# A change to a kernel

A Trainium2 kernel in raw Bass. Each change is traced through the code before it is run; then its result is given, and at the end why.

## The inputs

From the reference program:

~~~python
kernel_name = 'mk_perceiver_d4_seqx_r4_54b6b7'
~~~

The reference program's inputs, by name, type and shape:

~~~text
x: float32 [1, 128, 256]
ctx_1024: float32 [1, 12544, 256]
_lenS2: int32 [1]
mask_1x1xSxS2_if1: int32 [1, 1, 128, 12544]
L0_xattn_Wq: float32 [256, 256]
L0_xattn_Wk: float32 [256, 256]
L0_xattn_Wv: float32 [256, 256]
L0_xattn_gru_wi: float32 [768, 256]
L0_xattn_gru_wh: float32 [768, 256]
L0_xattn_gru_bi: float32 [768]
L0_xattn_gru_bh: float32 [768]
L0_xattn_slot_norm_w: float32 [256]
L0_xattn_input_norm_w: float32 [256]
L0_attn_qK: float32 [256, 256]
L0_attn_qV: float32 [256, 256]
L0_attn_kK: float32 [256, 256]
L0_attn_kV: float32 [256, 256]
L0_attn_vK: float32 [256, 256]
L0_attn_vV: float32 [256, 256]
L0_attn_pK: float32 [256, 256]
L0_attn_pV: float32 [256, 256]
L0_attn_fK: float32 [1024, 256]
L0_attn_fV: float32 [1024, 256]
L0_ffn_w_gate: float32 [768, 256]
L0_ffn_w_up: float32 [768, 256]
L0_ffn_w_down: float32 [256, 768]
L1_xattn_W: float32 [256, 256]
L1_xattn_b: float32 [256]
L1_attn_Wqkv: float32 [768, 256]
L1_attn_bqkv: float32 [768]
L1_attn_Wo: float32 [256, 256]
L1_attn_bo: float32 [256]
L1_ffn_Wg: float32 [256, 16]
L1_ffn_w1: float32 [16, 256, 1024]
L1_ffn_w2: float32 [16, 1024, 256]
L2_xattn_w_q: float32 [256, 256]
L2_xattn_w_k: float32 [256, 256]
L2_xattn_w_v: float32 [256, 256]
L2_xattn_w_o: float32 [256, 256]
L2_attn_Wq: float32 [256, 256]
L2_attn_Wk: float32 [256, 256]
L2_attn_Wv: float32 [256, 256]
L2_attn_Wb: float32 [256, 4]
L2_attn_conv_w_q: float32 [256, 4]
L2_attn_conv_w_k: float32 [256, 4]
L2_attn_conv_w_v: float32 [256, 4]
L2_attn_fir_short_w: float32 [4, 64, 5]
L2_attn_fir_long_w: float32 [4, 64, 64]
L2_attn_mlp_w1: float32 [272, 256]
L2_attn_mlp_b1: float32 [256]
L2_attn_mlp_w2: float32 [256, 4]
L2_attn_mlp_b2: float32 [4]
L2_attn_logit_temp: float32 [1]
L2_attn_conv_res_logit: float32 [4]
L2_attn_rms_w: float32 [64]
L2_attn_Wo: float32 [256, 256]
L2_ffn_wqkv: float32 [2, 256, 1536]
L2_ffn_q_scale: float32 [2, 64]
L2_ffn_k_scale: float32 [2, 64]
L2_ffn_wo: float32 [2, 512, 256]
L2_ffn_ln_g: float32 [2, 256]
L2_ffn_ln_b: float32 [2, 256]
L2_ffn_w1: float32 [2, 256, 1364]
L2_ffn_b1: float32 [2, 1364]
L2_ffn_w2: float32 [2, 682, 256]
L2_ffn_b2: float32 [2, 256]
L3_attn_Wq: float32 [256, 1024]
L3_attn_bq: float32 [1024]
L3_attn_Wkv: float32 [256, 256]
L3_attn_bkv: float32 [256]
L3_attn_Wo: float32 [1024, 256]
L3_ffn_t_emb: float32 [4, 256]
L3_ffn_sw1: float32 [256, 512]
L3_ffn_sb1: float32 [512]
L3_ffn_sw3: float32 [256, 512]
L3_ffn_sb3: float32 [512]
L3_ffn_sw2: float32 [512, 256]
L3_ffn_sb2: float32 [256]
L3_ffn_w1: float32 [8, 256, 256]
L3_ffn_b1: float32 [8, 256]
L3_ffn_w2: float32 [8, 256, 256]
L3_ffn_b2: float32 [8, 256]
~~~

## The kernel

This version passes the check below. Parts that the changes do not touch are left out, as marked.

~~~python
# ... lines 1 to 3 stand in the diff
from concourse import mybir
ALU = mybir.AluOpType
ACT = mybir.ActivationFunctionType
F32 = mybir.dt.float32
BF16 = mybir.dt.bfloat16
I32 = mybir.dt.int32
X_AXIS = mybir.AxisListType.X
PSUM_BANK = 512
P = 128
D = 256
DC = D // P
CTX = 12544
TILE = 7
GROUP = TILE * P
GROUPS = CTX // GROUP
KEYS_A = PSUM_BANK
KEYS_B = GROUP - KEYS_A
LN_EPS = 1e-5
MASKED = -1e30
ROUND = 12582912.0
class Stage:
    def __init__(self, nc, name):
        self.nc, self.name, self.sems = nc, name, {}
    def __enter__(self):
        self.mem = ExitStack()
        return self
    def sb(self, name, shape, dt=F32):
        return self.mem.enter_context(self.nc.sbuf_tensor(f"{self.name}_{name}", shape, dt))
    def psum(self, name, banks=1):
        return self.mem.enter_context(self.nc.psum_tensor(f"{self.name}_{name}", [P, banks * PSUM_BANK], F32))
    def __call__(self, name):
        if name not in self.sems:
            self.sems[name] = self.nc.alloc_semaphore(name=f"{self.name}_{name}")
        return self.sems[name]
    def __exit__(self, kind, *_):
        if kind is None:
            self.nc.clear_and_free_semaphores(list(self.sems.values()))
            self.nc.all_engine_barrier()
        self.mem.close()
def parts_of(buf, spec):
    at, parts = 0, {}
    for name, n in spec:
        parts[name] = buf[:, at:at + n]
        at += n
    return parts
class Weights:
    def __init__(self, nc, T, region):
        self.T, self.region = T, region
        self.arrived = {n: nc.alloc_semaphore(name=f"arrived_{n}") for n in HOMES}
    def buf(self, name):
        spec, at = HOMES[name]
        return self.region[:, at:at + sum(n for _, n in spec)]
    def parts(self, name):
        return parts_of(self.buf(name), HOMES[name][0])
    def fetch(self, eng, name):
        eng.dma_start(self.buf(name), self.T[f"w_{name}"]).then_inc(self.arrived[name], 16)
    def wait(self, eng, name):
        eng.wait_ge(self.arrived[name], 16)
def linked(eng, sem):
    count = [0]
    def link(ins):
        count[0] += 1
        ins.then_inc(sem, 1)
        eng.wait_ge(sem, count[0])
    return link
def await_count(eng, sem, count):
    if not (isinstance(count, int) and count <= 0):
        eng.wait_ge(sem, count)
def chunks(ap, n):
    return ap.rearrange("p (c n) -> p c n", n=n)
def spread(ap, n):
    return ap.unsqueeze(2).to_broadcast([ap.shape[0], ap.shape[1], n])
def repeat(ap, n):
    return ap.unsqueeze(1).to_broadcast([ap.shape[0], n, ap.shape[1]])
def product(pe, out, pairs):
    for i, (lhs, rhs) in enumerate(pairs):
        last = pe.matmul(out, lhs, rhs, start=i == 0, stop=i == len(pairs) - 1)
    return last
def transposes(pe, out, src, ident, n):
    for c in range(n):
        last = pe.transpose(out[:, c, :], src[:, c * P:(c + 1) * P], ident)
# ... lines 85 to 87 left out
def norm_vector(dve, link, st, tag, x, out, bufs, eps=LN_EPS):
# ... lines 89 to 99 left out
def softmax_vector(dve, link, st, tag, src, e, small, scale, mask=None):
    heads, n = e.shape[1], e.shape[2]
    if mask is not None:
        link(dve.scalar_tensor_tensor(out=e, in0=src, scalar=scale, in1=repeat(mask, heads),
                                      op0=ALU.mult, op1=ALU.add))
        src = e
    link(dve.tensor_reduce(small[:, 0, :], src, X_AXIS, ALU.max))
    dve.tensor_tensor(e, src, spread(small[:, 0, :], n), ALU.subtract).then_inc(st(f"{tag}_shifted"), 1)
    dve.wait_ge(st(f"{tag}_exp"), 1)
    link(dve.tensor_reduce(small[:, 1, :], e, X_AXIS, ALU.add))
# ... lines 110 to 125 left out
def stage_context(nc, K, T, name="load"):
    with Stage(nc, name) as st:
# ... lines 128 to 132 left out
        with nc.Block() as block:
            @block.sync
            def _(sp):
                def load(i, b, first=False):
                    group, tile = (i * 2 + b, i * (2 * TILE) + b * TILE) if first else \
                        (sp.snap(i * 2 + b), sp.snap(i * (2 * TILE) + b * TILE))
                    if not first:
# ... lines 140 to 143 left out
                load(0, 0, first=True)
                load(0, 1, first=True)
# ... lines 146 to 150 left out
            def _(act):
                def squares(i, b, first=False):
                    act.wait_ge(st(f"rows_in{b}"), i * 16 + 16)
                    if not first:
# ... lines 155 to 159 left out
                squares(0, 0, first=True)
                squares(0, 1, first=True)
# ... lines 162 to 167 left out
            def _(dve):
                def squares(i, b, first=False):
                    dve.wait_ge(st(f"rows_in{b}"), i * 16 + 16)
                    some = bass.ds(i * (2 * TILE) + b * TILE + HALF, TILE - HALF)
                    if not first:
# ... lines 173 to 175 left out
                    dve.tensor_reduce(ms[:, some], square_d[:, :], X_AXIS, ALU.add).then_inc(st("ms_d"), 1)
                squares(0, 0, first=True)
# ... lines 178 to 188 left out
def stage_slots(nc, K, T):
    with Stage(nc, "slots") as st:
# ... lines 191 to 225 left out
        with nc.Block() as block:
# ... lines 227 to 310 left out
            def _(dve):
# ... lines 312 to 314 left out
                def maxima(n):
                    g, b, a = n % GROUPS, n % 2, n % HELD
                    dve.wait_ge(st("scored"), n + 1)
                    dve.tensor_reduce(top[:, a], sc[b], X_AXIS, ALU.max).then_inc(st("top"), 1)
# ... lines 319 to 385 left out
        last = pe.transpose(out[:, h, :], e[:, h, :], ident)
# ... lines 387 to 391 left out
def stage_pattention(nc, K, T):
    with Stage(nc, "patt") as st:
# ... lines 394 to 417 left out
        t_of = {n: mm[:, 512 * i:512 * i + D].rearrange("p (c k) -> p c k", k=P) for i, n in enumerate("kqvp")}
# ... lines 419 to 544 left out
def stage_quantised(nc, K, T):
    with Stage(nc, "quant") as st:
# ... lines 547 to 570 left out
        for src, dst in ((up_n, upT), (gate_n, gateT)):
            for c in range(DC):
                for o in range(0, QC, 3):
                    lots.append(([src[:, o + j, c * P:(c + 1) * P] for j in range(3)], dst[:, c, o * P:(o + 3) * P]))
        for i in range(QC):
            lots.append(([down_n[:, o, i * P:(i + 1) * P] for o in range(DC)], downT[:, i, :]))
        with nc.Block() as block:
# ... lines 578 to 592 left out
            def _(pe):
                pe.wait_ge(st("weights_q"), 1)
                for n, (srcs, _) in enumerate(lots):
                    if n >= 2:
                        pe.wait_ge(st("lot_copied"), n - 1)
                    for j, src in enumerate(srcs):
                        last = pe.transpose(tr4[n % 2][:, j * P:(j + 1) * P], src, K.ident)
# ... lines 600 to 613 left out
            def _(dve):
                link = linked(dve, st("vector_step"))
                def quantise(n, x, src, signal):
                    dve.tensor_reduce(small[:, 0:1], src, X_AXIS, ALU.max, apply_absolute_value=True).then_inc(st("row_max"), 1)
# ... lines 618 to 620 left out
                    link(dve.tensor_scalar(x, src, small[:, 3:4], ROUND, ALU.mult, ALU.add))
# ... lines 622 to 626 left out
                link(dve.tensor_reduce(bmax[:, :], blocks, X_AXIS, ALU.max, apply_absolute_value=True))
# ... lines 628 to 633 left out
                for n, (srcs, dst) in enumerate(lots):
# ... lines 635 to 654 left out
class CtxAttention:
    def __init__(self, st, K, T, scale, qT, pad=None, load_rows=False):
        self.load_rows = load_rows
        self.st, self.K, self.T, self.scale, self.qT, self.pad = st, K, T, scale, qT, pad
# ... lines 659 to 669 left out
        st = self.st
# ... lines 671 to 681 left out
        st, K = self.st, self.K
# ... lines 683 to 716 left out
    def scalar(self, act):
        st = self.st
        def exponentials(g):
# ... lines 720 to 723 left out
            src = self.sc[g % 2] if self.pad is None else self.e[:, g % 2]
            act.activation(self.e[:, g % 2], src, ACT.Exp, bias=run[:, 1:2], scale=self.scale if self.pad is None else 1.0,
# ... lines 726 to 737 left out
    def vector(self, dve):
        st, acc = self.st, self.acc
        link = linked(dve, st("flash_step"))
        limit = -1.0 if self.pad is not None else -self.scale
        def maximum(g):
            new, old = self.run[:, g % 4], self.run[:, (g - 1) % 4]
            dve.wait_ge(st("scored"), g + 1)
            src = self.sc[g % 2]
            if self.pad is not None:
# ... lines 747 to 750 left out
                link(dve.scalar_tensor_tensor(out=self.e[:, g % 2], in0=src, scalar=self.scale, in1=self.e[:, g % 2],
                                              op0=ALU.mult, op1=ALU.add))
                link(dve.tensor_scalar(start, start, float(GROUP), None, ALU.subtract))
                src = self.e[:, g % 2]
            if g == 0:
                link(dve.memset(new[:, 2:3], 0.0))
                link(dve.tensor_reduce(new[:, 0:1], src, X_AXIS, ALU.max))
            else:
                link(dve.tensor_reduce(new[:, 5:6], src, X_AXIS, ALU.max))
# ... lines 760 to 992 left out
def stage_experts(nc, K, T):
    with Stage(nc, "moe") as st:
# ... lines 995 to 1027 left out
        with nc.Block() as block:
# ... lines 1029 to 1112 left out
            def _(dve):
# ... lines 1114 to 1120 left out
                link(dve.tensor_reduce(small[:, 0:1], mm2[:, 0:EXPERTS], X_AXIS, ALU.max))
# ... lines 1122 to 1125 left out
                link(dve.tensor_reduce(small[:, 3:4], g[:, :], X_AXIS, ALU.max))
# ... lines 1127 to 1132 left out
                link(dve.tensor_reduce(small[:, 4:5], seen[:, :], X_AXIS, ALU.add))
# ... lines 1134 to 1164 left out
SETS = 4
# ... lines 1166 to 1171 left out
class Ring:
    def __init__(self, st):
        self.st, self.place, self.count = st, {}, {"act": 0, "dve": 0}
# ... lines 1175 to 1188 left out
    def projected_in(self, u):
# ... lines 1190 to 1192 left out
        kind, p = ("keys", "values")[s // 2], 2 * (s % 2)
        return (kind, g + 1, p), (kind, g + 1, p + 1)
    def add(self, item, user):
        self.count[user] += 1
        self.place[item] = len(self.users)
        self.users.append((user, self.count[user]))
# ... lines 1199 to 1206 left out
    def await_emptied(self, eng, n):
        user, count = self.users[n]
        eng.wait_ge(self.st(f"emptied_{user}"), count)
# ... lines 1210 to 1213 left out
def stage_cross_heads(nc, K, T):
    with Stage(nc, "cross") as st:
# ... lines 1216 to 1236 left out
        marks = st.sb("marks", [P, 2 * SETS])
# ... lines 1238 to 1261 left out
        with nc.Block() as block:
# ... lines 1263 to 1283 left out
            def _(pe):
# ... lines 1285 to 1292 left out
                def project(item):
                    kind, g, p = item
                    ring.await_free(pe, item)
                    pe.wait_ge(st(f"ctxT_in{g % 2}"), 16 * (g // 2) + 16)
                    if kind == "keys":
# ... lines 1298 to 1376 left out
            def _(act):
                norm_scalar(act, st, "ln", lnb)
                def store(item):
                    if ring.user(item) == "act":
                        src, dst = (stored_keys if item[0] == "keys" else stored_values)(item)
                        ring.await_filled(act, item)
                        act.copy(dst, src).then_inc(st("emptied_act"), 1)
# ... lines 1384 to 1418 left out
            def _(dve):
# ... lines 1420 to 1432 left out
                def store(item):
                    if ring.user(item) == "dve":
                        src, dst = (stored_keys if item[0] == "keys" else stored_values)(item)
                        ring.await_filled(dve, item)
                        dve.tensor_copy(dst, src).then_inc(st("emptied_dve"), 1)
                def copy(u, t):
                    item = ("turn", u, t)
                    if ring.user(item) == "dve":
                        ring.await_filled(dve, item)
                        if u >= 2:
                            dve.wait_ge(st("attended"), u - 1)
                        dve.tensor_copy(eT[:, u % 2, t], bank(item)).then_inc(st("emptied_dve"), 1)
                def maxima(u, half):
                    g, s = u // SETS, u % SETS
                    if s == 0 and half == 0:
                        dve.wait_ge(st("mask"), g + 1)
                    if u >= 2 and half == 0:
                        ring.await_filled(dve, ("turn", u - 2, TILE - 1))
                    for j in range(SETS):
                        n = masked_before(u, half, j)
                        hd = s * SETS + j
                        if half == 0:
                            so_far, now = top[:, g % 2, hd:hd + 1], half_max[:, u % 2, j:j + 1]
                        else:
                            so_far, now = half_max[:, u % 2, j:j + 1], top[:, 1 - g % 2, hd:hd + 1]
                            dve.wait_ge(st("masked"), n - SETS + 1)
                        dve.memset(marks[:, SETS * half + j:SETS * half + j + 1], 0.0)
                        dve.wait_ge(st("scored"), n + 1)
                        dve.tensor_tensor_reduce(s_buf[:, u % 2, j, half_keys(half)], scores(j), mask[:, g % 2, half_keys(half)], 1.0, so_far,
                                                 ALU.add, ALU.max, now).then_inc(st("masked"), 1)
                def shifts(u):
                    g, s = u // SETS, u % SETS
                    heads = slice(s * SETS, (s + 1) * SETS)
                    dve.wait_ge(st("masked"), 2 * SETS * (u + 1))
                    if u >= 2:
                        dve.wait_ge(st("exp"), SETS * (u - 1))
                    dve.tensor_scalar(shift[:, u % 2], top[:, 1 - g % 2, heads], -SCALE, None, ALU.mult).then_inc(st("shift"), 1)
                    if s == SETS - 1:
                        if g:
                            dve.wait_ge(st("decay"), g)
                        dve.tensor_tensor(fell[:, :], top[:, g % 2], top[:, 1 - g % 2], ALU.subtract).then_inc(st("fell"), 1)
                def add(g):
                    item = ("decay", g)
                    ring.await_filled(dve, item)
                    dve.tensor_tensor(acc[:, :], acc[:, :], bank(item), ALU.mult).then_inc(st("emptied_dve"), 1)
                    ring.await_item(dve, item)
                    dve.wait_ge(st("attended"), SETS * (g + 1))
                    dve.tensor_tensor(acc[:, :], acc[:, :], attended[:, :], ALU.add).then_inc(st("added"), 1)
                    dve.wait_ge(st("added"), g + 1)
                for p in range(KEY_PIECES):
                    store(("keys", 0, p))
                for u in range(STEPS + 2):
                    if u < STEPS:
                        maxima(u, 0)
                    if 0 <= u - 1 < STEPS:
                        for t in range(TILE):
                            copy(u - 1, t)
                    if u < STEPS:
                        maxima(u, 1)
                        shifts(u)
                    if u >= SETS and u % SETS == 1:
                        add(u // SETS - 1)
                    for item in ring.projected_in(u):
                        if item[0] == "values" and item[1] >= 2:
                            dve.wait_ge(st("attended"), SETS * (item[1] - 1))
                        store(item)
                dve.wait_ge(st("acc_mm"), 1)
                heads = sc[:, 0:PSUM_BANK].rearrange("p (h r) -> p h r", r=COLS)
                link(dve.reciprocal(rsum[:, :], heads[:, :, HEAD16]))
                dve.tensor_tensor(o[:, :].rearrange("p (h d) -> p h d", d=HEAD16), heads[:, :, 0:HEAD16], spread(rsum[:, :], HEAD16),
                                  ALU.mult).then_inc(st("o"), 1)
                dve.wait_ge(st("oT_mm"), 1)
                dve.tensor_copy(oT[:, :], two(sc[:, PSUM_BANK:PSUM_BANK + D])).then_inc(st("oT"), 1)
                residual_vector(dve, st, K.x, sc[:, 2 * PSUM_BANK:2 * PSUM_BANK + D], "y_mm")
HEADS4, HEAD64 = 4, 64
CONV, SHORT, LONG = 4, 5, 64
LEVELS = 7
FLOOR = 0.08
GATE_IN = 16
DELTA_SPEC = [("wq", DC * D), ("wk", DC * D), ("wv", DC * D), ("wb", DC * HEADS4), ("conv", 3 * DC * CONV),
# ... lines 1513 to 1518 stand in the diff
        wqkv = [chunks(W[n], D) for n in ("wq", "wk", "wv")]
        wb, w1, w2, wo = chunks(W["wb"], HEADS4), chunks(W["w1"], D), chunks(W["w2"], 4), chunks(W["wo"], D)
        conv = W["conv"].rearrange("p (a c k) -> p a c k", a=3, c=DC)
        taps_short, taps_long = chunks(W["short"], SHORT), chunks(W["long"], LONG)
        join, joinT = chunks(W["join"], P), chunks(W["joinT"], P)
        PAD = LONG - 1
        h = st.sb("h", [P, D])
        hT = st.sb("hT", [P, DC, P])
        raw = st.sb("raw", [P, 3, DC, CONV - 1 + P])
        act_in = st.sb("act_in", [P, 3, DC, P])
# ... lines 1529 to 1534 stand in the diff
        zz = st.sb("zz", [P, 4, HEADS4, HEAD64])
        kb = st.sb("kb", [P, D])
        vb = st.sb("vb", [P, D])
        T3 = st.sb("T3", [P, 3, DC, P])
        beta = st.sb("beta", [P, HEADS4])
        norms = st.sb("norms", [P, 3, 8])
        A = st.sb("A", [P, 2, HEADS4, P])
        E = st.sb("E", [P, HEADS4, P])
        inv = st.sb("inv", [P, 2, HEADS4, P])
        EI = st.sb("EI", [P, HEADS4, P])
        attnT = st.sb("attnT", [P, HEADS4, P])
        u = st.sb("u", [P, D])
        stats = st.sb("stats", [P, HEADS4, 4, 4])
        mean = st.sb("mean", [P, 4, HEADS4])
        var = st.sb("var", [P, 4, HEADS4])
        msq = st.sb("msq", [P, 4, HEADS4])
        statsT = st.sb("statsT", [GATE_IN, HEADS4, P])
        gateT = st.sb("gateT", [P, DC, HEADS4 * P])
        probs = st.sb("probs", [P, HEADS4, 4])
        small = st.sb("small", [P, 2, HEADS4])
        temp = st.sb("temp", [P, 8])
        res = st.sb("res", [P, HEADS4])
        marks = st.sb("marks", [P, 4])
        o = st.sb("o", [P, D])
        oo = st.sb("oo", [P, D])
        oT = st.sb("oT", [P, DC, P])
        lnb = norm_buffers(st, "ln")
        b = [st.psum(f"bank{i}", 1) for i in range(8)]
        def two(ap):
            return ap.rearrange("p (c k) -> p c k", k=P)
        heads_of = lambda ap: ap.rearrange("p (h d) -> p h d", d=HEAD64)
        with nc.Block() as block:
            @block.sync
            def _(sp):
                K.local.fetch(sp, 0)
            @block.tensor
            def _(pe):
                pe.wait_ge(st("ln_done"), 1)
                transposes(pe, two(b[0][:, 0:D]), h, K.ident, DC).then_inc(st("hT_mm"), 1)
                K.weights.wait(pe, "delta")
                pe.wait_ge(st("hT"), 1)
                for a in range(3):
                    for c in range(DC):
                        last = product(pe, b[1 + a][:, c * P:(c + 1) * P], [(wqkv[a][:, k, c * P:(c + 1) * P], hT[:, k]) for k in range(DC)])
                last.then_inc(st("qkv_mm"), 1)
                product(pe, b[0][:, D:D + HEADS4], [(hT[:, k], wb[:, k]) for k in range(DC)]).then_inc(st("beta_mm"), 1)
                pe.wait_ge(st("silu"), 1)
                for a in range(2):
                    for c in range(DC):
                        last = pe.transpose(b[4][:, (a * DC + c) * P:(a * DC + c + 1) * P], qkvT[:, a, c], K.ident)
                for c in range(DC):
                    last = pe.transpose(b[5][:, c * P:(c + 1) * P], vT[:, c, PAD:], K.ident)
                last.then_inc(st("rows_mm"), 1)
                pe.wait_ge(st("unit"), 1)
                for c in range(DC):
                    for a, src in ((0, qk[:, 0]), (1, qk[:, 1])):
                        pe.transpose(b[6][:, (a * DC + c) * P:(a * DC + c + 1) * P], src[:, c * P:(c + 1) * P], K.ident)
                    last = pe.transpose(b[7][:, c * P:(c + 1) * P], kb[:, c * P:(c + 1) * P], K.ident)
                last.then_inc(st("T3_mm"), 1)
                pe.wait_ge(st("T3"), 1)
                qT, kT, kbT = T3[:, 0], T3[:, 1], T3[:, 2]
                for hd in range(HEADS4):
                    rows = slice(HEAD64 * (hd % 2), HEAD64 * (hd % 2) + HEAD64)
                    at, c = slice(hd * P, (hd + 1) * P), hd // 2
                    out = (b[1], b[2], b[3]) if hd % 2 == 0 else (b[0], b[4], b[5])
                    pe.matmul(out[0][:, at], kbT[rows, c], kT[rows, c], start=True, stop=True)
                    pe.matmul(out[1][:, at], kT[rows, c], kbT[rows, c], start=True, stop=True)
                    last = pe.matmul(out[2][:, at], kT[rows, c], qT[rows, c], start=True, stop=True)
                last.then_inc(st("A_mm"), 1)
                for n in range(1, LEVELS):
                    pe.wait_ge(st("E"), n)
# ... lines 1606 to 1611 stand in the diff
                        last = pe.matmul(b[6][:, hd * P:(hd + 1) * P], EI[:, hd], inv[:, 1, hd], start=True, stop=True)
                    last.then_inc(st("IEI_mm"), 1)
                pe.wait_ge(st("inv"), LEVELS)
                for hd in range(HEADS4):
                    last = pe.matmul(b[7][:, hd * HEAD64:(hd + 1) * HEAD64], inv[:, 1, hd], vb[:, hd * HEAD64:(hd + 1) * HEAD64], start=True, stop=True)
                last.then_inc(st("u_mm"), 1)
                pe.wait_ge(st("u"), 1)
# ... lines 1619 to 1629 stand in the diff
                last.then_inc(st("statsT_mm"), 1)
                pe.wait_ge(st("statsT"), 1)
                for c in range(DC):
                    cols = slice(c * P, (c + 1) * P)
                    last = product(pe, b[c][:, :].rearrange("p (h k) -> p h k", k=P),
                                   [(w1[:, k, cols], hT[:, k].unsqueeze(1).to_broadcast([P, HEADS4, P])) for k in range(DC)]
                                   + [(W["w1s"][0:GATE_IN, cols], statsT[:, :])])
                last.then_inc(st("gate_mm"), 1)
                pe.wait_ge(st("gateT"), 1)
                for hd in range(HEADS4):
                    last = product(pe, b[2][:, hd * 4:hd * 4 + 4], [(gateT[:, c, hd * P:(hd + 1) * P], w2[:, c]) for c in range(DC)])
                last.then_inc(st("logits_mm"), 1)
                pe.wait_ge(st("o"), 1)
                transposes(pe, two(b[3][:, 0:D]), o, K.ident, DC).then_inc(st("oT_mm"), 1)
                pe.wait_ge(st("oT"), 1)
                product(pe, b[3][:, D:2 * D], [(oT[:, c], wo[:, c]) for c in range(DC)]).then_inc(st("y_mm"), 1)
            @block.scalar
            def _(act):
# ... lines 1648 to 1654 stand in the diff
                act.activation(res[:, :], W["res"], ACT.Sigmoid).then_inc(st("res"), 1)
                link(act.activation(temp[:, 0:1], W["temp"], ACT.Abs))
                link(act.activation(temp[:, 1:2], temp[:, 0:1], ACT.Exp, scale=-1.0))
                act.activation(temp[:, 2:3], temp[:, 1:2], ACT.Ln, bias=1.0).then_inc(st("log"), 1)
                act.wait_ge(st("sumsq"), 1)
                act.activation(norms[:, 1, :], norms[:, 0, :], ACT.Sqrt).then_inc(st("lengths"), 1)
                act.wait_ge(st("msq"), 1)
                act.activation(stats[:, :, :, 3].rearrange("p h a -> p a h"), msq[:, :], ACT.Sqrt, scale=float(HEAD64)).then_inc(st("l2"), 1)
                act.wait_ge(st("gate_mm"), 1)
                for c in range(DC):
                    last = act.activation(gateT[:, c], b[c][:, :], ACT.Gelu, bias=W["b1"][:, c:c + 1])
                last.then_inc(st("gateT"), 1)
                softmax_scalar(act, st, "mix", probs[:, :], 1.0)
                act.wait_ge(st("o_msq"), 1)
                act.activation(norms[:, 1, 0:4], norms[:, 0, 0:4], ACT.Sqrt).then_inc(st("o_rms"), 1)
            @block.gpsimd
            def _(pool):
                pool.memset(raw[:, :, :, 0:CONV - 1], 0.0).then_inc(st("raw_zero"), 1)
                pool.memset(vT[:, :, 0:PAD], 0.0).then_inc(st("v_zero"), 1)
            @block.vector
            def _(dve):
                link = linked(dve, st("vector_step"))
                norm_vector(dve, link, st, "ln", K.x, h[:, :], lnb)
                dve.wait_ge(st("hT_mm"), 1)
                dve.tensor_copy(hT[:, :], two(b[0][:, 0:D])).then_inc(st("hT"), 1)
                dve.wait_ge(st("qkv_mm"), 1)
                K.weights.wait(dve, "delta")
                dve.wait_ge(st("raw_zero"), 1)
# ... lines 1683 to 1701 stand in the diff
                sq = zz[:, 0:2].rearrange("p a h d -> p (a h) d")
                qk_h = qk[:, :].rearrange("p a (h d) -> p (a h) d", d=HEAD64)
                link(dve.tensor_tensor(sq, qk_h, qk_h, ALU.mult))
                link(dve.tensor_reduce(norms[:, 0, :], sq, X_AXIS, ALU.add))
                link(dve.tensor_scalar(norms[:, 0, :], norms[:, 0, :], 1e-12, None, ALU.add))
                dve.memset(marks[:, 1:2], 0.0).then_inc(st("sumsq"), 1)
                dve.wait_ge(st("lengths"), 1)
                link(dve.reciprocal(norms[:, 2, :], norms[:, 1, :]))
                link(dve.tensor_tensor(qk_h, qk_h, spread(norms[:, 2, :], HEAD64), ALU.mult))
# ... lines 1711 to 1719 stand in the diff
                    link(dve.tensor_copy(A[:, 0, odd::2], two(src[0][:, :])[:, odd::2]))
                    link(dve.tensor_copy(A[:, 1, odd::2], two(src[1][:, :])[:, odd::2]))
                    link(dve.tensor_tensor(attnT[:, odd::2], two(src[2][:, :])[:, odd::2], repeat(W["upper"], 2), ALU.mult))
                link(dve.tensor_tensor(inv[:, 0], A[:, 0], repeat(join[:, 0], HEADS4), ALU.mult))
                link(dve.tensor_tensor(inv[:, 1], A[:, 1], repeat(joinT[:, 0], HEADS4), ALU.mult))
                link(dve.tensor_tensor(inv[:, 0], ident4, inv[:, 0], ALU.subtract))
                dve.tensor_tensor(inv[:, 1], ident4, inv[:, 1], ALU.subtract).then_inc(st("inv"), 1)
# ... lines 1727 to 1763 stand in the diff
                dve.tensor_copy(statsT[:, :], b[5][0:GATE_IN, :].rearrange("p (h k) -> p h k", k=P)).then_inc(st("statsT"), 1)
                dve.wait_ge(st("log"), 1)
                link(dve.tensor_scalar(temp[:, 3:4], W["temp"], 0.0, None, ALU.max))
                link(dve.tensor_tensor(temp[:, 4:5], temp[:, 3:4], temp[:, 2:3], ALU.add))
                link(dve.tensor_scalar(temp[:, 4:5], temp[:, 4:5], 1e-6, None, ALU.add))
                link(dve.reciprocal(temp[:, 5:6], temp[:, 4:5]))
                dve.wait_ge(st("logits_mm"), 1)
                flat = probs[:, :].rearrange("p h k -> p (h k)")
                link(dve.tensor_tensor(flat, b[2][:, 0:16], W["b2"], ALU.add))
                link(dve.tensor_scalar(flat, flat, temp[:, 5:6], None, ALU.mult))
                softmax_vector(dve, link, st, "mix", probs[:, :], probs[:, :], small[:, :, :], 1.0)
                link(dve.tensor_scalar(flat, flat, 1.0 - 2 * FLOOR, None, ALU.mult))
                link(dve.tensor_scalar(probs[:, :, 0:2], probs[:, :, 0:2], FLOOR, None, ALU.add))
                dve.wait_ge(st("res"), 1)
                link(dve.tensor_tensor(probs[:, :, 0], probs[:, :, 0], res[:, :], ALU.add))
                for a in range(4):
                    link(dve.tensor_tensor(zz[:, a], z[:, a], spread(probs[:, :, a], HEAD64), ALU.mult))
                link(dve.tensor_tensor(zz[:, 0:2], zz[:, 0:2], zz[:, 2:4], ALU.add))
                link(dve.tensor_tensor(heads_of(o[:, :]), zz[:, 0], zz[:, 1], ALU.add))
                link(dve.tensor_tensor(oo[:, :], o[:, :], o[:, :], ALU.mult))
                link(dve.tensor_reduce(norms[:, 0, 0:4], heads_of(oo[:, :]), X_AXIS, ALU.add))
                dve.tensor_scalar(norms[:, 0, 0:4], norms[:, 0, 0:4], 1.0 / HEAD64, 1e-5, ALU.mult, ALU.add).then_inc(st("o_msq"), 1)
                dve.wait_ge(st("o_rms"), 1)
                link(dve.reciprocal(norms[:, 2, 0:4], norms[:, 1, 0:4]))
                link(dve.tensor_tensor(heads_of(o[:, :]), heads_of(o[:, :]), spread(norms[:, 2, 0:4], HEAD64), ALU.mult))
                dve.tensor_tensor(o[:, :], o[:, :], W["rms_w"], ALU.mult).then_inc(st("o"), 1)
                dve.wait_ge(st("oT_mm"), 1)
                dve.tensor_copy(oT[:, :], two(b[3][:, 0:D])).then_inc(st("oT"), 1)
                residual_vector(dve, st, K.x, b[3][:, D:2 * D], "y_mm")
LAYERS, HEADS8 = 2, 8
INNER = HEADS8 * HEAD64
IC = INNER // P
HID = int(D * 4 * 2 / 3)
HC = -(-HID // P)
HPAD = HC * P
LOCAL_SPEC = [("wqkv", DC * 3 * INNER), ("wo", IC * D), ("w1", DC * 2 * HPAD), ("w2", HC * D), ("b1", 2 * HC),
              ("ln_g", D), ("ln_b", D), ("b2", D), ("qs", HEAD64), ("ks", HEAD64)]
ROTARY_SPEC = [("cq", HEAD64), ("sq", HEAD64), ("ck", HEAD64), ("sk", HEAD64), ("shift", P)]
LOCAL_SCALE = 8.0
class LocalWeights:
    def __init__(self, nc, T, rotary, layers):
        self.T, self.rotary, self.layers = T, rotary, layers
        self.arrived = [nc.alloc_semaphore(name=f"arrived_local{n}") for n in range(LAYERS)]
    def fetch(self, eng, n):
        if n == 0:
            eng.dma_start(self.rotary, self.T["w_rotary"]).then_inc(self.arrived[0], 16)
        eng.dma_start(self.layers[:, n], self.T["w_local"][n]).then_inc(self.arrived[n], 16)
    def wait(self, eng, n):
        eng.wait_ge(self.arrived[n], 16 if n else 32)
def stage_local(nc, K, T):
    with Stage(nc, "local") as st:
        R = parts_of(K.local.rotary, ROTARY_SPEC)
        layers = [parts_of(K.local.layers[:, n], LOCAL_SPEC) for n in range(LAYERS)]
        layers = [(W, chunks(W["wqkv"], 3 * INNER), chunks(W["wo"], D), chunks(W["w1"], 2 * HPAD), chunks(W["w2"], D)) for W in layers]
        x = st.sb("x", [P, D])
        hT = st.sb("hT", [P, DC, P])
        v = st.sb("v", [P, INNER])
        qk = st.sb("qk", [P, 2, HEADS8, HEAD64])
        turned = st.sb("turned", [P, 2, HEADS8, HEAD64])
        norms = st.sb("norms", [P, 3, 16])
        table = st.sb("table", [P, 4, HEAD64])
        qkT = st.sb("qkT", [P, 2, IC, P])
        pr = st.sb("pr", [P, HEADS8, P])
        prT = st.sb("prT", [P, HEADS8, P])
        small = st.sb("small", [P, 2, HEADS8])
        o = st.sb("o", [P, INNER])
        oT = st.sb("oT", [P, IC, P])
        n2 = st.sb("n2", [P, D])
        n2T = st.sb("n2T", [P, DC, P])
        gel = st.sb("gel", [P, HC, P])
        hidT = st.sb("hidT", [P, HC, P])
        lnb = norm_buffers(st, "ln")
        ln2b = norm_buffers(st, "ln2")
        big = [st.psum(f"big{i}", 2) for i in range(3)]
        mm = [st.psum(f"mm{i}", 1) for i in range(2)]
        three = lambda ap: ap.rearrange("p (c k) -> p c k", k=P)
        with nc.Block() as block:
            @block.sync
            def _(sp):
                K.local.fetch(sp, 1)
# ... lines 1844 to 1846 left out
            def _(pe):
                for n, (W, wqkv, wo, w1, w2) in enumerate(layers):
# ... lines 1849 to 1865 left out
                    for hd in range(HEADS8):
                        rows, c = slice(HEAD64 * (hd % 2), HEAD64 * (hd % 2) + HEAD64), hd // 2
# ... lines 1868 to 1875 left out
                    for hd in range(HEADS8):
                        last = pe.matmul(mm[1][:, hd * HEAD64:(hd + 1) * HEAD64], prT[:, (hd % 2) * IC + hd // 2],
                                         v[:, hd * HEAD64:(hd + 1) * HEAD64], start=True, stop=True)
# ... lines 1879 to 1896 left out
            def _(act):
                norm_scalar(act, st, "ln", lnb)
                for n, (W, *_) in enumerate(layers):
# ... lines 1900 to 1902 left out
                    act.wait_ge(st("var"), n + 1)
# ... lines 1904 to 1910 left out
            def _(dve):
# ... lines 1912 to 1914 left out
                for n, (W, *_) in enumerate(layers):
# ... lines 1916 to 1919 left out
                    HH = HEAD64 // 2
                    for a, (c, s, w) in enumerate((("cq", "sq", "qs"), ("ck", "sk", "ks"))):
# ... lines 1922 to 1926 left out
                    both = big[0][:, :].rearrange("p (h d) -> p h d", d=HEAD64)
# ... lines 1928 to 1930 left out
                    dve.tensor_reduce(norms[:, 0], flat(turned), X_AXIS, ALU.add).then_inc(st("sumsq"), 1)
# ... lines 1932 to 1934 left out
                    link(dve.tensor_tensor(flat(qk), flat(qk), spread(norms[:, 2], HEAD64), ALU.mult))
# ... lines 1936 to 1958 left out
                    dve.tensor_scalar(ln2b[1][:, 2:3], ln2b[1][:, 1:2], LN_EPS, None, ALU.add).then_inc(st("var"), 1)
# ... lines 1960 to 2139 left out
def width(spec):
    return sum(n for _, n in spec)
HOMES = {
    "slots": (SLOT_SPEC, 0), "patt": (PATT, width(SLOT_SPEC)), "quant": (QUANT_SPEC, 0), "padded": (PADDED_SPEC, width(QUANT_SPEC)),
    "fold": (FOLD_SPEC, 0), "moe": (MOE_SPEC, width(FOLD_SPEC)), "cross": (CROSS_SPEC, width(FOLD_SPEC) + width(MOE_SPEC)),
    "delta": (DELTA_SPEC, width(FOLD_SPEC) + width(MOE_SPEC) + width(CROSS_SPEC)),
    "mqa": (MQA_SPEC, 0), "hashed": (HASH_SPEC, width(MQA_SPEC)),
}
REGION = max(at + width(spec) for spec, at in HOMES.values())
# ... lines 2149 to 2158 left out
def layouts(a):
# ... lines 2160 to 2193 left out
    taps = lambda w: in_chunks(w.reshape(D, -1))
    w1 = g("mlp_w1")
    joins = [((i >> (n + 1)) == (j >> (n + 1))) & ((i >> n) % 2 == 1) & ((j >> n) % 2 == 0) for n in range(LEVELS)]
    out["w_delta"] = packed(DELTA_SPEC, dict(
        wq=in_chunks(g("Wq")), wk=in_chunks(g("Wk")), wv=in_chunks(g("Wv")), wb=in_chunks(g("Wb")),
        conv=np.concatenate([taps(g("conv_w_" + s)) for s in "qkv"], axis=1), short=taps(g("fir_short_w")), long=taps(g("fir_long_w")),
# ... lines 2200 to 2214 left out
    half = np.arange(0, HEAD64, 2, dtype=f)
    t = np.arange(P, dtype=f)
    freqs = np.tile(t[:, None] * (f(1.0) / f(10000.0) ** (half / f(HEAD64)))[None, :], (1, 2))
    growth = np.tile(((half + f(0.4 * HEAD64)) / f(1.4 * HEAD64))[None, :] ** ((t - P // 2) / f(P // 2))[:, None], (1, 2))
    sign = np.where(np.arange(HEAD64) < HEAD64 // 2, -1, 1).astype(f)[None, :]
# ... lines 2220 to 2236 left out
def perceiver(nc, T, out):
    keep = ExitStack()
    with keep:
        def sb(name, shape, dt=F32):
            return keep.enter_context(nc.sbuf_tensor(name, shape, dt))
        K = Kept()
        out_written = nc.alloc_semaphore(name="out_written")
        K.x = sb("x_kept", [P, D])[:, :]
        K.weights = Weights(nc, T, sb("weights_region", [P, REGION])[:, :])
        consts = sb("consts", [P, 3 * P])
        K.ident, K.causal, K.before = (consts[:, i * P:(i + 1) * P] for i in range(3))
        with Stage(nc, "first") as st:
# ... lines 2249 to 2255 left out
        for span in (range(0, 4), range(4, 6), range(6, 7), range(7, 9), range(9, 10), range(10, 12)):
            with ExitStack() as held:
# ... lines 2258 to 2266 left out
                if span[0] == 7:
                    K.local = LocalWeights(nc, T, hold("rotary", [P, width(ROTARY_SPEC)])[:, :], hold("local_layers", [P, LAYERS, width(LOCAL_SPEC)]))
# ... lines 2269 to 2276 left out
def kernel(**inputs):
    import concourse.bacc as bacc
    from concourse.bass_utils import run_bass_kernel_spmd
# ... lines 2280 to 2282 left out
    for name, a in arrays.items():
        T[name] = nc.dram_tensor(f"in_{name}", a.shape, mybir.dt.from_np(a.dtype), kind="ExternalInput").ap()
    out = nc.dram_tensor("out_0", (P, D), F32, kind="ExternalOutput").ap()
    for name, shape in SCRATCH.items():
        T[name] = nc.dram_tensor(name, shape, F32, kind="Internal").ap()
# ... lines 2288 to 2290 left out
~~~

## The check

Each version is built for the chip and then run in the instruction-level simulator with its race detector on. The run must end, and the outputs must be finite and agree with the reference within bounds. A version can fail by a data race, a semaphore race, a deadlock, NaN or inf, wrong values, a read of memory that it has not written, or a refusal by the build. The simulator fills memory that was never written with NaN and refuses most reads of bytes that still belong to an earlier tile.

## Change 1, to the kernel above

~~~diff
--- before.py
+++ after.py
@@ -1,3 +1,4 @@
+import itertools
 from contextlib import ExitStack
 import numpy as np
 import concourse.bass as bass
@@ -1513,6 +1514,17 @@
               ("short", DC * SHORT), ("long", DC * LONG), ("w1", DC * D), ("w1s", D), ("b1", DC), ("w2", DC * 4), ("b2", 16),
               ("temp", 1), ("res", HEADS4), ("rms_w", D), ("wo", DC * D), ("upper", P), ("join", LEVELS * P),
               ("joinT", LEVELS * P)]
+FIR_CHAINS = 2 * DC
+SHORT_FIR, LONG_FIR, LATE_FIR = range(3)
+FIR_OPS = DC * (SHORT + LONG)
+def fir_order():
+    for k in range(LONG // 2):
+        for c in range(DC):
+            yield LONG_FIR, c, k
+            yield LATE_FIR, c, LONG // 2 + k
+    for k in range(SHORT):
+        for c in range(DC):
+            yield SHORT_FIR, c, k
 def stage_delta(nc, K, T):
     with Stage(nc, "delta") as st:
         W = K.weights.parts("delta")
@@ -1529,6 +1541,7 @@
         act_sig = st.sb("act_sig", [P, 3, DC, P])
         vT = st.sb("vT", [P, DC, PAD + P])
         firs = st.sb("firs", [P, 2, DC, P])
+        late = st.sb("late", [P, DC, P])
         qkvT = st.sb("qkvT", [P, 2, DC, P])
         qk = st.sb("qk", [P, 2, D])
         z = st.sb("z", [P, 4, HEADS4, HEAD64])
@@ -1606,6 +1619,12 @@
                     for hd in range(HEADS4):
                         last = pe.matmul(b[4][:, hd * P:(hd + 1) * P], E[:, hd], inv[:, 0, hd], start=True, stop=True)
                     last.then_inc(st("EI_mm"), 1)
+                    if n == LEVELS - 1:
+                        pe.wait_ge(st("firs"), 1)
+                        for a in range(2):
+                            for c in range(DC):
+                                last = pe.transpose(b[1][:, (a * DC + c) * P:(a * DC + c + 1) * P], firs[:, a, c], K.ident)
+                        last.then_inc(st("firs_mm"), 1)
                     pe.wait_ge(st("EI"), n)
                     for hd in range(HEADS4):
                         pe.matmul(b[5][:, hd * P:(hd + 1) * P], inv[:, 1, hd], EI[:, hd], start=True, stop=True)
@@ -1619,11 +1638,6 @@
                 for hd in range(HEADS4):
                     last = pe.matmul(b[7][:, D + hd * HEAD64:D + (hd + 1) * HEAD64], attnT[:, hd], u[:, hd * HEAD64:(hd + 1) * HEAD64], start=True, stop=True)
                 last.then_inc(st("delta_mm"), 1)
-                pe.wait_ge(st("firs"), 1)
-                for a in range(2):
-                    for c in range(DC):
-                        last = pe.transpose(b[4][:, (a * DC + c) * P:(a * DC + c + 1) * P], firs[:, a, c], K.ident)
-                last.then_inc(st("firs_mm"), 1)
                 pe.wait_ge(st("stats"), 1)
                 for hd in range(HEADS4):
                     last = pe.transpose(b[5][0:GATE_IN, hd * P:(hd + 1) * P], stats[:, hd].rearrange("p a s -> p (a s)"), K.ident)
@@ -1648,7 +1662,7 @@
                 link = linked(act, st("scalar_step"))
                 norm_scalar(act, st, "ln", lnb)
                 K.weights.wait(act, "delta")
-                act.wait_ge(st("conved"), 1)
+                act.wait_ge(st("conved"), 3 * DC * CONV)
                 act.activation(act_sig[:, :], act_in[:, :], ACT.Sigmoid).then_inc(st("sigmoid"), 1)
                 act.wait_ge(st("beta_mm"), 1)
                 act.activation(beta[:, :], b[0][:, D:D + HEADS4], ACT.Sigmoid).then_inc(st("beta"), 1)
@@ -1683,19 +1697,30 @@
                 dve.wait_ge(st("v_zero"), 1)
                 for a in range(3):
                     link(dve.tensor_copy(raw[:, a, :, CONV - 1:], two(b[1 + a][:, 0:D])))
-                def fir(out, src, taps, width):
-                    link(dve.tensor_scalar(out, src[:, 0:P], taps[:, 0:1], None, ALU.mult))
-                    for k in range(1, width):
-                        ins = dve.scalar_tensor_tensor(out=out, in0=src[:, k:k + P], scalar=taps[:, k:k + 1], in1=out,
-                                                       op0=ALU.mult, op1=ALU.add)
-                        link(ins)
-                for a in range(3):
-                    for c in range(DC):
-                        fir(act_in[:, a, c], raw[:, a, c], conv[:, a, c], CONV)
-                dve.memset(marks[:, 0:1], 0.0).then_inc(st("conved"), 1)
+                def tap(out, src, taps, k, first):
+                    if first:
+                        return dve.tensor_scalar(out, src[:, k:k + P], taps[:, k:k + 1], None, ALU.mult)
+                    return dve.scalar_tensor_tensor(out=out, in0=src[:, k:k + P], scalar=taps[:, k:k + 1], in1=out, op0=ALU.mult, op1=ALU.add)
+                for k in range(CONV):
+                    for a in range(3):
+                        for c in range(DC):
+                            if k:
+                                dve.wait_ge(st("conved"), (k - 1) * 3 * DC + a * DC + c + 1)
+                            tap(act_in[:, a, c], raw[:, a, c], conv[:, a, c], k, k == 0).then_inc(st("conved"), 1)
+                fir_places = iter([(n, kind, c, k) for n, (kind, c, k) in enumerate(fir_order())])
+                def filter_some(count):
+                    for n, kind, c, k in itertools.islice(fir_places, count):
+                        if n >= FIR_CHAINS:
+                            dve.wait_ge(st("filtered"), n - FIR_CHAINS + 1)
+                        if kind == SHORT_FIR:
+                            tap(firs[:, 0, c], vT[:, c, PAD - SHORT + 1:], taps_short[:, c], k, k == 0).then_inc(st("filtered"), 1)
+                        else:
+                            out = firs[:, 1, c] if kind == LONG_FIR else late[:, c]
+                            tap(out, vT[:, c], taps_long[:, c], k, k in (0, LONG // 2)).then_inc(st("filtered"), 1)
                 dve.wait_ge(st("sigmoid"), 1)
                 link(dve.tensor_tensor(vT[:, :, PAD:], act_in[:, 2], act_sig[:, 2], ALU.mult))
                 dve.tensor_tensor(qkvT[:, :], act_in[:, 0:2], act_sig[:, 0:2], ALU.mult).then_inc(st("silu"), 1)
+                filter_some(8)
                 dve.wait_ge(st("rows_mm"), 1)
                 link(dve.tensor_copy(qk[:, :].rearrange("p a d -> p (a d)"), b[4][:, :]))
                 link(dve.tensor_copy(z[:, 3].rearrange("p h d -> p (h d)"), b[5][:, 0:D]))
@@ -1711,9 +1736,11 @@
                 dve.wait_ge(st("beta"), 1)
                 link(dve.tensor_tensor(heads_of(vb[:, :]), z[:, 3], spread(beta[:, :], HEAD64), ALU.mult))
                 dve.tensor_tensor(heads_of(kb[:, :]), heads_of(qk[:, 1]), spread(beta[:, :], HEAD64), ALU.mult).then_inc(st("unit"), 1)
+                filter_some(8)
                 dve.wait_ge(st("T3_mm"), 1)
                 link(dve.tensor_copy(T3[:, 0:2], b[6][:, :].rearrange("p (a c k) -> p a c k", a=2, k=P)))
                 dve.tensor_copy(T3[:, 2], two(b[7][:, 0:D])).then_inc(st("T3"), 1)
+                filter_some(12)
                 dve.wait_ge(st("A_mm"), 1)
                 ident4 = repeat(K.ident, HEADS4)
                 for odd, src in ((0, (b[1], b[2], b[3])), (1, (b[0], b[4], b[5]))):
@@ -1727,37 +1754,42 @@
                 dve.wait_ge(st("inv"), 1)
                 for n in range(1, LEVELS):
                     dve.tensor_tensor(E[:, :], A[:, 1], repeat(joinT[:, n], HEADS4), ALU.mult).then_inc(st("E"), 1)
+                    filter_some(8)
                     dve.wait_ge(st("EI_mm"), n)
                     dve.tensor_copy(EI[:, :], two(b[4][:, :])).then_inc(st("EI"), 1)
+                    filter_some(14)
+                    if n == LEVELS - 2:
+                        dve.wait_ge(st("filtered"), FIR_OPS)
+                        dve.tensor_tensor(firs[:, 1], firs[:, 1], late[:, :], ALU.add).then_inc(st("firs"), 1)
+                    if n == LEVELS - 1:
+                        dve.wait_ge(st("firs_mm"), 1)
+                        link(dve.tensor_copy(z[:, 0:2].rearrange("p a h d -> p (a h d)"), b[1][:, :]))
                     dve.wait_ge(st("IEI_mm"), n)
                     link(dve.tensor_tensor(inv[:, 0], inv[:, 0], two(b[5][:, :]), ALU.subtract))
                     dve.tensor_tensor(inv[:, 1], inv[:, 1], two(b[6][:, :]), ALU.subtract).then_inc(st("inv"), 1)
                     dve.wait_ge(st("inv"), n + 1)
                 dve.wait_ge(st("u_mm"), 1)
                 dve.tensor_copy(u[:, :], b[7][:, 0:D]).then_inc(st("u"), 1)
-                for c in range(DC):
-                    fir(firs[:, 0, c], vT[:, c, PAD - SHORT + 1:], taps_short[:, c], SHORT)
-                    fir(firs[:, 1, c], vT[:, c], taps_long[:, c], LONG)
-                dve.memset(marks[:, 2:3], 0.0).then_inc(st("firs"), 1)
                 dve.wait_ge(st("delta_mm"), 1)
                 link(dve.tensor_copy(z[:, 2], heads_of(b[7][:, D:2 * D])))
-                dve.wait_ge(st("firs_mm"), 1)
-                link(dve.tensor_copy(z[:, 0:2].rearrange("p a h d -> p (a h d)"), b[4][:, :]))
                 z16, zz16 = (t[:, :].rearrange("p a h d -> p (a h) d") for t in (z, zz))
                 f16 = lambda t: t[:, :].rearrange("p a h -> p (a h)")
                 stat = lambda k: stats[:, :, :, k].rearrange("p h a -> p a h")
-                link(dve.tensor_reduce(f16(mean), z16, X_AXIS, ALU.add))
-                link(dve.tensor_reduce(f16(msq), z16, X_AXIS, ALU.add, apply_absolute_value=True))
-                link(dve.tensor_scalar(stat(2), msq[:, :], 1.0 / HEAD64, None, ALU.mult))
+                dve.tensor_reduce(f16(msq), z16, X_AXIS, ALU.add, apply_absolute_value=True).then_inc(st("sums"), 1)
+                dve.tensor_reduce(f16(mean), z16, X_AXIS, ALU.add).then_inc(st("sums"), 1)
+                dve.wait_ge(st("sums"), 1)
+                dve.tensor_scalar(stat(2), msq[:, :], 1.0 / HEAD64, None, ALU.mult)
+                dve.wait_ge(st("sums"), 2)
                 link(dve.tensor_scalar(f16(mean), f16(mean), 1.0 / HEAD64, None, ALU.mult))
-                link(dve.tensor_copy(stat(0), mean[:, :]))
+                dve.tensor_copy(stat(0), mean[:, :])
                 link(dve.tensor_tensor(zz16, z16, spread(f16(mean), HEAD64), ALU.subtract))
                 link(dve.tensor_tensor(zz16, zz16, zz16, ALU.mult))
+                dve.tensor_tensor(f16(mean), f16(mean), f16(mean), ALU.mult)
                 link(dve.tensor_reduce(f16(var), zz16, X_AXIS, ALU.add))
                 link(dve.tensor_scalar(f16(var), f16(var), 1.0 / HEAD64, None, ALU.mult))
-                link(dve.tensor_copy(stat(1), var[:, :]))
-                link(dve.tensor_tensor(f16(mean), f16(mean), f16(mean), ALU.mult))
                 dve.tensor_tensor(f16(msq), f16(mean), f16(var), ALU.add).then_inc(st("msq"), 1)
+                dve.tensor_copy(stat(1), var[:, :]).then_inc(st("stat_rows"), 1)
+                dve.wait_ge(st("stat_rows"), 1)
                 dve.wait_ge(st("l2"), 1)
                 dve.memset(marks[:, 3:4], 0.0).then_inc(st("stats"), 1)
                 dve.wait_ge(st("statsT_mm"), 1)
~~~

### Trace

1. The hunks in order.
   - `import itertools` is added.
   - `FIR_CHAINS`, the three kinds, `FIR_OPS` and the generator `fir_order()` are added.
   - SBUF `late` `[P, DC, P]` fp32 is added, 1 KiB per partition.
   - PE: the transposes of `firs` move from `b[4]` after `delta_mm` to `b[1]` inside level `n == LEVELS - 1`, with `firs` and `firs_mm`.
   - ACT: the wait on `conved` becomes `3 * DC * CONV`.
   - DVE: `fir` is replaced by `tap`. The convolution over `act_in`/`raw` counts on `conved`, and `filter_some` counts on `filtered`, writing `firs` and `late`.
   - DVE: `filter_some(8)`, `(8)`, `(12)` are placed outside the levels and `(8)`, `(14)` inside each. The join of `late` and the copy of `b[1]` into `z[:, 0:2]` sit in the levels.
   - DVE: the statistics on `mean`, `msq`, `var`, `stats`, `zz` are reordered, with `sums` and `stat_rows`.

2. Convolution. The op index is m = 6k + 2a + c, and the wait before it is `(k - 1) * 3 * DC + a * DC + c + 1` = m - 5.
   - At m = 6 the wait is 1, so op 0, which wrote the same `act_in[:, 0, 0]`, has finished.
   - At m = 15 the wait is 10, covering op 9. At m = 23 the wait is 18, covering op 17.
   - The accumulator is touched at distance 6 and the wait covers exactly that distance. `raw` is written by linked copies, its head by the Pool memset behind `raw_zero`.
   - ACT waits for 24, and 3 * 2 * 4 = 24. This closes.

3. Size of the filter sequence. The first loop gives 32 * 2 * 2 = 128 ops and the second 5 * 2 = 10, so 138. `FIR_OPS` = 2 * (5 + 64) = 138. Batches: 8 + 8 + 12 = 28 before the levels, then 22 per level, giving 50, 72, 94, 116, 138 after levels 1 to 5. At level 5 (`n == LEVELS - 2`) all are issued, and `dve.wait_ge(st("filtered"), FIR_OPS)` can be met. Level 6 finds the iterator empty, which `islice` accepts.

4. Long chains. Does op n wait for the op it continues? Ops run LONG c0, LATE c0, LONG c1, LATE c1, then repeat, so distance 4.
   - The wait is `n - FIR_CHAINS + 1` = n - 3. At n = 4 it is 1, so op 0 is done. At n = 64 it is 61, so op 60 is done. At n = 127 it is 124, so op 123 is done.
   - `k in (0, LONG // 2)` makes the first op of each of the four chains a plain `tensor_scalar`, so neither `firs[:, 1]` nor `late` is read before its first write.
   - The largest slice start is 63, ending at 191 = PAD + P. In range.

5. Short chains. Is the distance still 4? The second loop yields only SHORT c0, SHORT c1 per k:
   - op 128: k = 0, c = 0, writes `firs[:, 0, 0]`
   - op 129: k = 0, c = 1, writes `firs[:, 0, 1]`
   - op 130: k = 1, c = 0, reads `in1=out` = `firs[:, 0, 0]` and writes it
   - op 131: k = 1, c = 1, the same on `firs[:, 0, 1]`

   The distance is 2. Before op 130 the wait is 130 - 4 + 1 = 127, met when ops 0 to 126 have incremented. Ops 127, 128 and 129 may be outstanding. Op 128 is the producer of op 130's `in1`. For op 132 the wait is 129, covering ops 0 to 128, while its producer is op 130. For op 137 the wait is 134, while its producer 135 makes the count 136. Eight ops, 130 to 137, lack the wait they need.

6. Does another wait fall between them? At level 5 `filter_some(8)` takes ops 116 to 123 and `filter_some(14)` takes 124 to 137. Ops 128 to 137 are all in that one batch, and the loop body holds nothing but the `filtered` wait. The `EI_mm` wait comes before op 124. The wait for 138 comes after op 137. Nothing closes the gap.

7. Does the queue itself order them? The Trainium skill's Vector engine page states that the DRAIN between Vector ops does not make a same-engine read-after-write safe. It also says that on silicon one intervening Vector op removed the stale read, and here one op does intervene. That is an observed timing on the chip, not an ordering edge, so it bears on the values more than on the detector. The kernel treats even distant dependences as needing a counted wait: `maxima` in the cross stage waits `masked` for `n - SETS + 1` on an accumulator four steps back, and step 2's chain does so at distance 6. With an access-level detector, the write of op 128 and the read of op 130 are unordered.

8. Placement of the transposes. Is `b[1]` free at level 6? DVE reads `b[1]` in the linked `A` copies, before the first `inv` increment, and PE passes `E` at 6, issued later by DVE. `st("firs")` is raised after the 138 wait, so `firs[:, 0]` is covered too. Later `gate_mm` writes `b[1]` after `statsT`, which follows the linked copy out of `b[1]`. Closed.

9. Can the levels deadlock? PE at level 6 issues `EI_mm`, then waits for `firs`, raised by DVE in level 5. DVE raises `EI` before waiting on `firs_mm`, and PE needs no later DVE step for that signal. No cycle.

10. Statistics. `msq` is summed first and `sums` at 1 covers its reading; `sums` at 2 covers `mean`. The in-place square of `mean` comes after the linked subtraction, and the linked reduce and scale of `var` stand between it and the `msq` add. The Vector queue is strict FIFO per the Trainium skill, and those linked waits on later ops stand behind the square. `stat(1)` is followed by `stat_rows`, and ACT's column 3 is separate. Less exposed than step 5, since there each dependent op is preceded by a wait beyond its producer.

11. Weighing. Space grows by 1 KiB, the join is legal, and the counts terminate. The fault met first is the short filter: ops 130 to 137 read and rewrite `firs[:, 0, c]` with a wait two increments short, on every schedule. Values may well be right if the ops run in sequence, but the race detector is on. The forecast is a data race on `firs` within the Vector engine.

Verdict before the run: it fails with a data race (chance of passing: 7 in 100).

### Result

The version failed with a data race.

~~~text
RaceCondition: Single-core race (core 0)
READ(delta_firs) without proper synchronization with prior op WRITE(delta_firs) which is DVE instruction #2599, but this READ is only synchronized with DVE instructions through #2597.
Prior Instruction I-15102 : DVE TensorScalarPtr wait:S[delta_filtered]>=125 out=[dt.float32@delta_firs_set:[[512, 128], [1, 128]]] in=[dt.float32@delta_vT_set+59:[[382, 128], [1, 128]], dt.float32@weights_region_set+6738:[[16433, 128], [1, 1]]] op0=AluOpType.mult reverse0=False op1=AluOpType.bypass reverse1=False apply_transpose=False is_tensor_scalar_addr=False is_scalar_tensor_tensor=False is_tensor_tensor_scan=False negate_second_output=False  update:S[delta_filtered]++1
Current Instruction I-15106 : DVE TensorScalarPtr wait:S[delta_filtered]>=127 out=[dt.float32@delta_firs_set:[[512, 128], [1, 128]]] in=[dt.float32@delta_vT_set+60:[[382, 128], [1, 128]], dt.float32@weights_region_set+6739:[[16433, 128], [1, 1]], dt.float32@delta_firs_set:[[512, 128], [1, 128]]] op0=AluOpType.mult reverse0=False op1=AluOpType.add reverse1=False apply_transpose=False is_tensor_scalar_addr=False is_scalar_tensor_tensor=True is_tensor_tensor_scan=False negate_second_output=False  update:S[delta_filtered]++1
~~~

## Trying a fix

Step 5 found this fault: instruction I-15102 is op 128 (wait 125), I-15106 is op 130 (wait 127), and #2599 is op 128 against coverage through #2597, op 126. Short ops need distance `DC`; the long ones keep `FIR_CHAINS`.

~~~diff
--- before.py
+++ after.py
@@ -1712,5 +1712,5 @@
                     for n, kind, c, k in itertools.islice(fir_places, count):
                         if n >= FIR_CHAINS:
-                            dve.wait_ge(st("filtered"), n - FIR_CHAINS + 1)
+                            dve.wait_ge(st("filtered"), n - (DC if kind == SHORT_FIR else FIR_CHAINS) + 1)
                         if kind == SHORT_FIR:
                             tap(firs[:, 0, c], vT[:, c, PAD - SHORT + 1:], taps_short[:, c], k, k == 0).then_inc(st("filtered"), 1)
~~~

Op 130 now waits for 129 and op 137 for 136, so each short op's producer is covered. Every count is reached by earlier Vector ops, so no deadlock or space is added. The remaining risk is in the reordered statistics, where DVE writes `stat(1)` while ACT may write column 3 of `stats`; the bytes are disjoint, and the linked waits cover the unsignalled ops. A pass is likely. Chance of passing: 88 in 100.

The patched version passed the check.

The passed run confirms that the wait at distance `DC`, which asks for a larger count, closes the reported race, and that the reordered statistics and the moved transposes pass the check; the patched version was not run on a chip. The patch cures the fault. In the short filter two ops instead of four may now be outstanding, which is all that its two chains allow. Ops 128 and 129 wait for a larger count than they need, since they start their chains. The long chains keep theirs.

## Why change 1 failed

The deciding rule is the message's: a read on the same engine must be synchronised with the earlier write it depends on. The Vector engine page of the Trainium skill agrees that the DRAIN does not make this safe, but it also reports that one intervening Vector op removed the stale read. One op intervenes here, so harm on a chip is unclear (not run). Before the change, `fir` linked each op and waited for it.

The trace in hindsight. Steps 5 and 6 decided it, and both hold: the distance, and the lack of any other wait inside the batch.

The patched version keeps the `b[1]` transposes, the level order and the statistics, so its pass settles steps 8, 9 and 10 for the check, though not for the chip. Step 7 left the chip's values open, and they remain so. No deciding step rested on left-out lines.

To carry over. When interleaved accumulation chains share one counted semaphore, recompute the distance between two ops on the same accumulator for every phase of the order, especially a tail with fewer chains, and compare it with the wait's offset.
